# A change to a kernel

A Trainium2 kernel in raw Bass. Each change is traced through the code before it is run; then its result is given, and at the end why.

## The inputs

From the reference program:

~~~python
kernel_name = 'mk_rec_standalone_d1_rec_r8_705aee'
_drawn_inputs = setup_inputs
def setup_inputs(seed: int=0):
    np.random.seed(seed)
    _w = jnp.asarray
    def _rec_inputs():
        import jax
        import jax.numpy as jnp
        _rk = jax.random.key(seed)
        r_input = jax.random.randint(jax.random.fold_in(_rk, 1), (512, 200), 23, 149997, jnp.int32)
        return r_input
    r_input = _rec_inputs()
    def _L0_rec_setup():
        import jax, jax.numpy as jnp
        import numpy as np
        NTOKEN = 18750
        NINP = 64
        NHID = 2 * NINP
        NEDGE = 300000
        B, L = (64, 200)
        def gcn_conv(x, W, b, src, dst, n):
            h = x @ W
            deg = jnp.zeros((n,), h.dtype).at[dst].add(1.0) + 1.0
            dinv = jax.lax.rsqrt(deg)
            norm = dinv[src] * dinv[dst]
            agg = jax.ops.segment_sum(h[src] * norm[:, None], dst, num_segments=n)
            return agg + h * (dinv * dinv)[:, None] + b
        key = jax.random.key(seed)
        ks = jax.random.split(key, 8)
        def xavier(k, shape):
            scale = (2.0 / (shape[0] + shape[1])) ** 0.5
            return scale * jax.random.normal(k, shape, jnp.float32)
        emb = xavier(ks[0], (NTOKEN, NINP)).at[0].set(0.0)
        W1 = xavier(ks[1], (NINP, NHID))
        b1 = jnp.zeros((NHID,), jnp.float32)
        W2 = xavier(ks[2], (NHID, NINP))
        b2 = jnp.zeros((NINP,), jnp.float32)
        edge_index = jax.random.randint(ks[3], (2, NEDGE), 0, NTOKEN, dtype=jnp.int32).astype(jnp.int64)
        inp = jax.random.randint(ks[4], (B, L), 0, NTOKEN, dtype=jnp.int32).astype(jnp.int64)
        input_timestamp = jax.random.randint(ks[5], (B, L), 0, 37500, dtype=jnp.int32).astype(jnp.int64)
        return {'emb': emb, 'W1': W1, 'b1': b1, 'W2': W2, 'b2': b2, 'input': inp, 'input_timestamp': input_timestamp, 'edge_index': edge_index}
    _L0_rec_all = _L0_rec_setup()
    _L0_rec_in = {k: v for k, v in _L0_rec_all.items() if k in ('emb', 'W1', 'b1', 'W2', 'b2', 'input_timestamp', 'edge_index')}
    del _L0_rec_all
    return {'r_input': r_input, 'L0_rec_emb': _L0_rec_in['emb'], 'L0_rec_W1': _L0_rec_in['W1'], 'L0_rec_b1': _L0_rec_in['b1'], 'L0_rec_W2': _L0_rec_in['W2'], 'L0_rec_b2': _L0_rec_in['b2'], 'L0_rec_input_timestamp': _L0_rec_in['input_timestamp'], 'L0_rec_edge_index': _L0_rec_in['edge_index']}
def setup_inputs(seed=0):
    import zlib
    import numpy as np
    out = dict(_drawn_inputs(seed))
    spreads = {'L0_rec_b1': (0.0, 0.1), 'L0_rec_b2': (0.0, 0.1)}
    factors = {'L0_rec_emb': 8.0, 'L0_rec_W1': 8.0}
    for name, (base, spread) in spreads.items():
        noise = np.random.default_rng([zlib.crc32(name.encode()), seed]).standard_normal(out[name].shape)
        drawn = base * np.exp(spread * noise) if base else spread * noise
        out[name] = jnp.asarray(drawn.astype(out[name].dtype))
    for name, factor in factors.items():
        out[name] = (out[name] * factor).astype(out[name].dtype)
    return out
~~~

## The kernel

This version passes the check below. Parts that the changes do not touch are left out, as marked.

~~~python
import struct
from contextlib import ExitStack
import concourse.bass as bass
from concourse import mybir
ALU = mybir.AluOpType
ACT = mybir.ActivationFunctionType
AX = mybir.AxisListType
F32 = mybir.dt.float32
BF16 = mybir.dt.bfloat16
I32 = mybir.dt.int32
I16 = mybir.dt.int16
P = 128
NODES, F, HID, EDGES = 18750, 64, 128, 300000
# ... lines 14 to 23 left out
BLOCKS = -(-NODES // P)
BB = 8
NBATCH = 19
PADB = BB * NBATCH
FULLB = NODES // P
TAIL = NODES - FULLB * P
PARTS = 3
ROW = PARTS * F
ARENA = 260 * ROW
CHUNKS, SB = 5, 16
COLS = (1 << SB) // P
ALL = CHUNKS * COLS
FOUR = 4 * COLS
ROWS = ALL // P
EC = 2352
EFULL = EDGES // P
EREST = EDGES - EFULL * P
ECOLS = EFULL + 2
NOWHERE = 19000
NOSRC = 32767
# ... lines 44 to 53 stand in the diff
ROOM, QROW = 32, 64
SEEN = 3 * QROW
UNIT, OU = 4, 64
PER_Q = (QROW - ROOM) // UNIT
PER_CELL = WIN * PER_Q
HALF_U = OU // 2
OT = 2 * SPE
BT = 8
HB = BT // 2
NB = -(-ST // BT)
# ... lines 64 to 69 left out
DEEP = 3
# ... lines 71 to 81 left out
NROWS = BLOCKS * P
# ... lines 83 to 96 left out
def gcn_program(nc, r_input, emb, w1, b1, w2, b2, edges, out):
# ... lines 98 to 100 left out
    over = nc.dram_tensor("over", (GT * P, PER_CELL), F32, kind="Internal").ap()
    table1 = nc.dram_tensor("table1", (BLOCKS * P, ROW), BF16, kind="Internal").ap()
# ... lines 103 to 105 left out
    with ctx:
        def sb(name, shape, dt):
            return ctx.enter_context(nc.sbuf_tensor(name, shape, dt))
        def sem(name):
            return ctx.enter_context(nc.semaphore(name))
        arena = sb("arena", [P, ARENA], BF16)
        xtab = arena[:, 0:PADB * ROW]
        xtab4 = xtab.rearrange("p (b a f) -> p b a f", a=PARTS, f=F)
        acc = arena[:, PADB * ROW:PADB * ROW + 2 * PADB * F].bitcast(F32)
        acc3 = acc.rearrange("p (b f) -> p b f", f=F)
# ... lines 116 to 152 left out
        iorep = sb("iorep", [P, BLOCKS, TT], BF16)
        oh = sb("oh", [P, max(BLOCK_BUFS * BLOCKS * HH, DEEP * BT * SUP * P)], BF16)
        grow_t = sb("grow_t", [P, max(STEP_BUFS * P * HH, DEEP * BT * ROW)], BF16)
        steps_oh = grow_t[:, 0:STEP_BUFS * P * HH].rearrange("p (s e) -> p s e", s=STEP_BUFS)
        block_oh = oh[:, 0:BLOCK_BUFS * BLOCKS * HH].rearrange("p (s e) -> p s e", s=BLOCK_BUFS)
# ... lines 158 to 164 left out
        res = sb("res", [P, 2, BB * F], F32)
        zt = res
# ... lines 167 to 194 left out
        dinv = sb("dinv", [P, PADB], F32)
        deg = sb("deg", [P, PADB], F32)
        nwt = sb("nwt", [P, PADB], F32)
        diff = sb("diff", [P, P], F32)
        stepsum = sb("stepsum", [P, PADB], F32)
        colf = sb("colf", [P, P], F32)
        rowf = sb("rowf", [P, 1], F32)
        ident = sb("ident", [P, P], F32)
        ident_h = sb("ident_h", [P, P], BF16)
        ones = sb("ones", [P, P], BF16)
        onesf = sb("onesf", [P, P], F32)
        minus_h = onesf[:, 0:P // 2].bitcast(BF16)
        zero = sb("zero", [P, BLOCKS], BF16)
# ... lines 208 to 214 left out
        w12 = sb("w12", [P, P], F32)
# ... lines 216 to 227 left out
        lrow = sb("lrow", [P, F], F32)
        fill = res[:, :, :].rearrange("p n f -> p (n f)")[:, 0:FILL * F]
        xblk = stepsum[:, :]
        xsrc = sb("xsrc", [P, 1], I32)
        xdsf = sb("xdsf", [P, 1], F32)
        xoh = diff[:, 0:P // 2].bitcast(BF16)
        xends = sb("xends", [1, 2], F32)
        xends_i = sb("xends_i", [1, 2], I32)
# ... lines 236 to 241 stand in the diff
        w_in = sem("w_in")
        req_in = sem("req_in")
        iotas = sem("iotas")
        const = sem("const")
        hist_oh = sem("hist_oh")
        hist_mm = sem("hist_mm")
        hist_steps = sem("hist_steps")
        hist_lanes = sem("hist_lanes")
        nlo_ready = sem("nlo_ready")
        counted = sem("counted")
        step = sem("step")
        deg_steps = sem("deg_steps")
        deg_ready = sem("deg_ready")
        root = sem("root")
        scaled = sem("scaled")
        hi_done = sem("hi_done")
        mid_done = sem("mid_done")
        lo_done = sem("lo_done")
# ... lines 260 to 309 left out
        x_oh = sem("x_oh")
        x_mm = sem("x_mm")
        x_chain = sem("x_chain")
        held = sem("held")
        setup_mm = sem("setup_mm")
        w_turned = sem("w_turned")
        w_made = sem("w_made")
        node_tr = sem("node_tr")
# ... lines 318 to 323 stand in the diff
        unit_hi = sem("unit_hi")
        unit_res = sem("unit_res")
        unit_mid = sem("unit_mid")
        unit_lo = sem("unit_lo")
        tab1_out = [sem(f"tab1_out{n}") for n in range(UR)]
        tab_in = [sem(f"tab_in{n}") for n in range(4)]
        x_sums = sem("x_sums")
        x_out = sem("x_out")
# ... lines 332 to 344 left out
        PIECES = [(0, 37), (37, 74), (74, 110), (110, BLOCKS)]
        steps = []
        turns = []
        done, cur, other = 0, k_b, k_a
        CUT = 3 * COLS
        def cut_last():
            what, stride, src, dst, before, wide, cut = steps[-1]
            assert what == "exchange" and stride < COLS
            steps[-1] = (what, stride, src, dst, before, wide, CUT)
            return done + (0 if cut else 2)
        for k in range(1, SB + 1):
# ... lines 356 to 358 left out
            for bit in range(k - 1, -1, -1):
# ... lines 360 to 364 left out
                if fresh:
                    done = cut_last()
                    turns.append((done, cur, CHUNKS))
# ... lines 368 to 372 left out
        for k in range(SB + 1, SB + 4):
            done = cut_last()
            turns.append((done, cur, CHUNKS if k == SB + 1 else 4))
# ... lines 376 to 391 left out
            turns.append((done, cur, wide // COLS))
# ... lines 393 to 400 left out
        TURNED = [sum(t[2] for t in turns[:n]) for n in range(len(turns) + 1)]
        HALVES_AT, upto = [], AT_ONCE
        for i, what in enumerate(steps):
            n = PER_TURN if what[0] in ("from_l", "from_t", "units") else PER_STEP[i % len(PER_STEP)]
            HALVES_AT.append(range(min(upto, HALVES), min(upto + n, HALVES)))
            upto += n
        TURN_STEP = [i for i, what in enumerate(steps) if what[0] in ("from_l", "from_t", "units")]
        BUILT = [HALVES_AT[i].start for i in TURN_STEP]
        LAST_TURN = BUILT.index(HALVES)
# ... lines 410 to 439 left out
        LATE = [sl for sl in range(SPE) if close_batch(sl) - 2 < LISTED]
# ... lines 441 to 460 left out
        PLAN, MINI = zip(*(planned(layer) for layer in range(2)))
        ITEMS = [[item for now in plan for item in now] for plan in PLAN]
# ... lines 463 to 538 left out
        def bank_plan(layer):
            last = {bank: (0, 0, ("half", -1)) for bank in (0, 1, 4, 5, 6, 7)}
# ... lines 541 to 543 left out
            def take(j, who, until):
                nonlocal count
                bank = min((b for b in last if last[b][1] <= j), key=lambda b: last[b][0])
# ... lines 547 to 559 left out
        HALF_BANK, GUEST_BANK = zip(*(bank_plan(layer) for layer in range(2)))
        GUEST_BANK[0][("turn", 0)] = (7, None)
        def b3(x):
            return x.rearrange("p (b f) -> p b f", f=F)
# ... lines 564 to 572 left out
        def _(sp):
# ... lines 574 to 582 left out
            sp.dma_start(b2r[:, :], b2.rearrange("(a f) -> a f", a=1).to_broadcast([P, F])).then_inc(w_in, 16)
# ... lines 584 to 588 left out
            sp.dma_start(acc3[:, 0:FULLB, :], emb[0:FULLB * P, :].rearrange("(b p) f -> p b f", p=P)).then_inc(emb_in, 16)
            sp.dma_start(acc3[0:TAIL, FULLB, :], emb[FULLB * P:NODES, :]).then_inc(emb_in, 16)
            for g in range(NBATCH):
                sp.wait_ge(lo_done, g + 1)
                sp.dma_start(table[g * BB * P:(g + 1) * BB * P, :].rearrange("(b p) f -> p b f", p=P),
                             xtab[:, g * BB * ROW:(g + 1) * BB * ROW].rearrange("p (b f) -> p b f", f=ROW)).then_inc(tab_out, 16)
# ... lines 595 to 615 left out
            def unit_out(layer, u, b, n):
# ... lines 617 to 620 left out
                else:
                    sp.wait_ge(unit_x, NU + u + 1)
                    sp.wait_ge(tab1_out[u % UR], rows_out(u, u % UR))
                    for b1, n1, row in stores(b, n):
                        sp.dma_start(nodes[row:row + n1 * P, :].rearrange("(b p) f -> p b f", p=P),
                                     acc3[:, b1:b1 + n1, :]).then_inc(tab1_out[u % UR], 16)
            rows = out.rearrange("a b f -> (a b) f").rearrange("(p r t) f -> p r (t f)", p=P, t=FILL)
            def fill_part(i):
                if i == 0:
                    sp.wait_ge(tab1_out[LAST_UNIT % UR], rows_out(LAST_UNIT + 1, LAST_UNIT % UR))
                    sp.dma_start(lrow[:, :], nodes[LAST_AT:LAST_AT + 1, :].to_broadcast([P, F])).then_inc(last_in, 16)
# ... lines 632 to 634 left out
            def sources_in(layer, p):
# ... lines 636 to 639 left out
                sp.dma_start(srow[:, p % SBUFS, 0:n * P],
                             srel[p * BT:p * BT + n, :].rearrange("t e -> (t e)").rearrange("(a x) -> a x", a=1)
                             .to_broadcast([P, n * P])).then_inc(srow_in[p % SBUFS], 16)
# ... lines 643 to 673 left out
        def _(pool):
# ... lines 675 to 747 left out
            for layer in range(2):
                rows_of = (table, table1)[layer]
                if layer == 0:
                    pool.wait_ge(tab_out, 16 * NBATCH)
# ... lines 752 to 755 left out
                for half, what, n, q in ISSUED[layer]:
# ... lines 757 to 770 left out
                    else:
# ... lines 772 to 774 left out
                        kind, blk, part = ITEMS[layer][n]
# ... lines 776 to 791 left out
                with pool.If(many >= 1):
# ... lines 793 to 808 left out
                    else:
                        for b, n, rows in NODE_ROWS:
                            pool.dma_start(nodes[rows:rows + n * P, :].rearrange("(b p) f -> p b f", p=P),
                                           acc3[:, b:b + n, :]).then_inc(x_out, 16)
                        pool.wait_ge(x_out, X_ROWS)
                        pool.dma_start(fill.rearrange("p (t f) -> p t f", f=F),
                                       nodes[LAST_AT:LAST_AT + 1, :].unsqueeze(1).to_broadcast([P, FILL, F])).then_inc(x_out, 16)
                        pool.wait_ge(x_out, X_ROWS + 16)
                        pool.dma_start(result.rearrange("(p r t) f -> p r (t f)", p=P, t=FILL),
                                       fill.unsqueeze(1).to_broadcast([P, RT // FILL, FILL * F])).then_inc(x_out, 16)
                        pool.wait_ge(x_out, X_ROWS + 32)
                        pool.sem_inc(round_done, 1)
                        with pool.Fori(0, RCOLS // ROUND) as r:
                            pool.wait_ge(out_idx, r + 1)
                            pool.sem_inc(held, 1)
                            for t in range(ROUND):
                                pool.indirect_dma_start(
                                    out=acc[:, t * F:(t + 1) * F], out_offset=None, in_=nodes,
                                    in_offset=bass.IndirectOffsetOnAxis(ap=oidx[:, 0, t:t + 1], axis=0)).then_inc(gathered[t // OG], 16)
                            for q in range(QG):
                                pool.wait_ge(gathered[q], (r + 1) * (16 * OG) + 16 * ring_used(2, q))
                                pool.sem_inc(held, 1)
                                for t in range(q * OG, (q + 1) * OG):
                                    pool.indirect_dma_start(
                                        out=result, out_offset=bass.IndirectOffsetOnAxis(ap=oidx[:, 1, t:t + 1], axis=0),
                                        in_=acc[:, t * F:(t + 1) * F], in_offset=None,
# ... lines 835 to 842 left out
        def _(act):
            act.wait_ge(setup_mm, 1)
            act.wait_ge(w_in, 64)
            act.activation(w1t[:, 0:F], psum[6][:, 0:F], ACT.Copy).then_inc(w_turned, 1)
            act.activation(w1t[:, F:2 * F], psum[6][:, 0:F], ACT.Copy).then_inc(w_turned, 1)
            act.activation(b1r[:, :], b1r[:, :], ACT.Copy, scale=b1s[:, 0:1]).then_inc(w_turned, 1)
            act.wait_ge(setup_mm, 3)
            act.activation(w12[0:F, 0:F], psum[5][0:F, 0:F], ACT.Copy).then_inc(w_made, 1)
            act.activation(w12[F:2 * F, F:2 * F], psum[5][F:2 * F, 0:F], ACT.Copy).then_inc(w_made, 1)
            act.activation(c12[:, :], psum[4][:, 0:F], ACT.Copy).then_inc(w_made, 1)
            act.wait_ge(nlo_ready, 1)
            act.activation(first_sign[:, :], nlo[:, 0:1], ACT.Sign)
            def lanes(lo, up):
                for s, n in enumerate(LANES_BY_ACT):
                    if lo <= n < up:
                        if s >= STEP_BUFS:
                            act.wait_ge(hist_mm, LANES_BY_ACT[s - STEP_BUFS] + 1)
                        for t in range(HH):
# ... lines 861 to 885 stand in the diff
            for what, k, src, dst, before, wide, cut in steps:
                if what in ("from_l", "from_t", "units"):
                    lanes(lanes_before(n_turn - 1) if n_turn else 0, lanes_before(n_turn))
                    if what != "from_l":
                        for c in range(turns[n_turn][2]):
                            to = dst[:, c * COLS:(c + 1) * COLS]
                            if k == SB + 1 and c == 4:
                                to = k_e[:, :]
                            if what == "units" and k == SB + 3 and c:
                                to = turns[n_turn][1][:, c * COLS:(c + 1) * COLS]
# ... lines 896 to 902 stand in the diff
                    weigh_after(n_turn)
                    n_turn += 1
            for n in (1, 3):
                act.wait_ge(lead_mm, n + 1)
                act.activation(v_row[:, n * COLS:(n + 1) * COLS], psum[n][:, :], ACT.Copy).then_inc(lead_act, 1)
            def rank(g, half):
                span = slice(half * TILES // 2, (half + 1) * TILES // 2)
                n = (g - 1) * 2 + half
# ... lines 911 to 919 left out
            for layer in range(2):
                for j in range(NB + LAG):
                    if j < NB:
                        act.wait_ge(ymm, layer * NB + j + 1 - DEEP + FREE)
                        for h in range(HB):
                            act.wait_ge(gmm, HB * layer * NB + HB * j + h + 1)
                            act.activation(grow[:, (layer * NB + j) % DEEP, h * 2 * ROW:(h + 1) * 2 * ROW],
                                           psum[HALF_BANK[layer][HB * j + h][0]][:, 0:2 * ROW],
                                           ACT.Copy).then_inc(evac, 1)
                    if layer and j == FILL_FROM - 3:
                        act.wait_ge(last_in, 16)
                        act.activation(fill.rearrange("p (t f) -> p t f", f=F), lrow[:, :].unsqueeze(1).to_broadcast([P, FILL, F]),
                                       ACT.Copy).then_inc(fill_ready, 1)
                    if layer == 0 and 1 <= j < RANKED:
                        rank(EARLY + (j - 1) // 2, (j - 1) % 2)
                    if layer == 0:
                        for u, b, n in units_at(0, j - 3):
# ... lines 937 to 939 left out
                            act.activation(xpart[:, u % UR, 0:n, 0, :], acc3[:, b:b + n, :], ACT.Copy).then_inc(unit_hi, 1)
                        for u, b, n in units_at(0, j - 5):
                            act.wait_ge(unit_res, u + 1)
                            act.activation(xpart[:, u % UR, 0:n, 1, :], b3(xres[:, u % UR, 0:n * F]), ACT.Copy).then_inc(unit_mid, 1)
        @block.tensor
        def _(pe):
# ... lines 946 to 950 left out
            pe.transpose(psum[6][:, 0:F], w1s[:, :], ident[0:F, 0:F]).then_inc(setup_mm, 1)
            pe.wait_ge(w_turned, 3)
            pe.matmul(psum[5][:, 0:F], w1t[:, :], w2s[:, :], start=True, stop=True).then_inc(setup_mm, 1)
            pe.matmul(psum[4][:, 0:F], b1r[:, :], w2s[:, :], start=True, stop=True).then_inc(setup_mm, 1)
            def count_half(n):
                blk = block_oh[:, n % BLOCK_BUFS, :].rearrange("p (s j t) -> p s j t", s=HH // TT, t=TT)
                pe.wait_ge(hist_oh, n + 1)
                if n in LANES_BY_DVE:
                    s = LANES_BY_DVE.index(n)
                    lane = lane_oh[:, s % LANE_BUFS, :].rearrange("p (s j t) -> p s j t", s=HH // TT, t=TT)
                    pe.wait_ge(hist_lanes, s + 1)
                else:
                    s = LANES_BY_ACT.index(n)
# ... lines 964 to 1014 stand in the diff
                if EV[n][1]:
                    pe.wait_ge(ev_act, EV[n][1])
                for c in range(units):
                    if c * COLS == CUT:
                        pe.wait_ge(k_stage, ready)
                    for q in range(COLS // P):
# ... lines 1021 to 1030 stand in the diff
            for c in range(CHUNKS):
                for q in range(4):
                    for h in range(2):
                        mm = pe.matmul(psum[c][:, q * P:(q + 1) * P], lead_h[:, h, 4 * c + q:4 * c + q + 1].to_broadcast([P, P]),
                                       ident_h[:, :], start=(h == 0), stop=(h == 1))
                mm.then_inc(lead_mm, 1)
            def turn_cells(g):
                pe.wait_ge(rel_ready, g + 1)
                bank, before = GUEST_BANK[0][("turn", g)]
                if g:
                    bank_free(*before)
                pe.transpose(psum[bank][:, 0:P], turn_row[:, g % 2, :], ident[:, :]).then_inc(cell_tr, 1)
# ... lines 1043 to 1055 left out
            for layer in range(2):
                tab_seen = [0]
                def table_to(blk):
                    while layer and tab_seen[0] < len(PIECES) and blk >= (PIECES[tab_seen[0] - 1][1] if tab_seen[0] else 0):
# ... lines 1060 to 1062 left out
                for i, item in enumerate(ITEMS[layer]):
                    out_of[item] = i % OHRING
                place = {item: i for i, item in enumerate(ITEMS[layer])}
                def gather(j, t):
                    c = j * BT + t
                    w = c % CELLS
                    table_to(min(w * WIN + WIN, BLOCKS) - 1)
                    bank = psum[HALF_BANK[layer][HB * j + t // 2][0]]
                    for q in range(WIN):
                        mm = pe.matmul(bank[q * ROOM:(q + 1) * ROOM, t % 2 * ROW:(t % 2 + 1) * ROW],
                                       s_oh[:, j % SBUFS, t * P + q * ROOM:t * P + (q + 1) * ROOM],
                                       xtab[:, (w * WIN + q) * ROW:(w * WIN + q + 1) * ROW], start=True, stop=True)
                    if t % 2:
                        mm.then_inc(gmm, 1)
                def sums(sl, k):
                    return py[sl % 2][:, k * ROW:(k + 1) * ROW]
                def own_rows(sl):
                    b = first_block(sl)
                    table_to(min(b + SUP, BLOCKS) - 1)
# ... lines 1082 to 1086 left out
                def surplus(j):
                    mini = []
                    for item in PLAN[layer][j]:
                        kind, blk, n = item
                        if kind == "o":
                            u = rows_in(item)
                            for k in range(SUP):
                                mm = pe.matmul(sums(blk, k), ooh[:, out_of[item], k * P:(k + 1) * P], zring[:, u, :],
                                               start=False, stop=False)
                            mm.then_inc(zmm, 1)
                        else:
                            mini.append(item)
                    if mini:
                        pe.wait_ge(flag_ready, 1)
                        bank, before = GUEST_BANK[layer][("mini", LATE.index(MINI[layer][j]))]
                        bank_free(*before)
                        pt = psum[bank]
                        ring = [rows_in(item) for item in mini]
                        for k in range(SUP):
                            for n, u in enumerate(ring):
                                mm = pe.matmul(pt[:, k * ROW:(k + 1) * ROW], ooh[:, out_of[mini[n]], k * P:(k + 1) * P], zring[:, u, :],
                                               start=(n == 0), stop=(n == 1))
                                if k == SUP - 1:
                                    mm.then_inc(zmm, 1)
                def scatter(j, t):
# ... lines 1112 to 1117 left out
                    for k in range(SUP):
                        mm = pe.matmul(sums(sl, k), dwin[:, (layer * NB + j) % DEEP, t, k * P:(k + 1) * P],
                                       grow[:, (layer * NB + j) % DEEP, t * ROW:(t + 1) * ROW],
                                       start=False, stop=(w == CELLS - 1 and k == SUP - 1))
                    if t == BT - 1 or c == ST - 1:
                        mm.then_inc(ymm, 1)
# ... lines 1124 to 1132 left out
                for j in range(NB):
                    pe.wait_ge(d_ready, layer * NB + j + 1)
                    if layer == 0:
# ... lines 1136 to 1138 left out
                        if j == OVER_AT:
                            pe.wait_ge(o_ready, 1)
                            pe.wait_ge(targets_ready, GT)
                            bank, before = GUEST_BANK[0][("over", 0)]
                            bank_free(*before)
                            for h in range(2):
                                mm = pe.transpose(psum[bank][:, h * SPE:(h + 1) * SPE], o_keys[0:SPE, h * P:(h + 1) * P], ident[0:SPE, 0:SPE])
                            mm.then_inc(o_tr, 1)
                        if j == FLAG_AT:
                            pe.wait_ge(bad_ready, 1)
                            pe.wait_ge(o_sources, 1)
                            bank, before = GUEST_BANK[0][("flag", 0)]
                            bank_free(*before)
                            pe.matmul(psum[bank][:, 0:1], ones[:, :], bad_h[:, :], start=True, stop=True).then_inc(bad_mm, 1)
# ... lines 1153 to 1163 left out
                with pe.If(many >= 1):
                    pe.wait_ge(x_keys, 16 * (layer + 1))
                    for c in range(CHUNKS):
                        for q in range(4):
                            mm = pe.transpose(psum[c][:, q * P:(q + 1) * P], k_a[:, c * COLS + q * P:c * COLS + (q + 1) * P], ident[:, :])
                        mm.then_inc(x_turn, 1)
                    with pe.Fori(0, ALL) as t:
                        pe.wait_ge(x_idx, t + (layer * ALL + 1))
                        pe.transpose(psum[7][0:1, 0:P], xdsf[:, 0:1], ident[:, :]).then_inc(x_tr, 1)
# ... lines 1173 to 1177 left out
                        with pe.Fori(0, s + 1) as j:
                            visits.add()
                            pe.wait_ge(x_oh, visits.value())
                            for a in range(PARTS):
                                mm = pe.matmul(psum[6][:, 0:F], xoh, zring[:, 0, a * F:(a + 1) * F],
                                               start=(a == 0), stop=(a == PARTS - 1))
                            mm.then_inc(x_mm, 1)
# ... lines 1185 to 1187 left out
        def _(dve):
# ... lines 1189 to 1192 left out
            def note(ins):
                at[0] += 1
                ins.then_inc(step, 1)
            def link(ins):
                at[0] += 1
                ins.then_inc(step, 1)
                dve.wait_ge(step, at[0])
            def compared(to, d, m, n):
                return dve.tensor_tensor(to.rearrange("p (s j t) -> p s j t", s=HH // TT, t=TT),
                                         iorep[:, 0:m, :].unsqueeze(1).to_broadcast([P, HH // TT, m, TT]),
                                         d[:, n * HH:(n + 1) * HH].rearrange("p (s t) -> p s t", t=TT).unsqueeze(2)
                                         .to_broadcast([P, HH // TT, m, TT]), ALU.is_equal)
            def one_hots(n):
                if n >= BLOCK_BUFS:
                    dve.wait_ge(hist_mm, n - BLOCK_BUFS + 1)
                compared(block_oh[:, n % BLOCK_BUFS, :], dhi, BLOCKS, n).then_inc(hist_oh, 1)
                if n in LANES_BY_DVE:
                    s = LANES_BY_DVE.index(n)
                    if s >= LANE_BUFS:
                        dve.wait_ge(hist_mm, LANES_BY_DVE[s - LANE_BUFS] + 1)
# ... lines 1213 to 1215 left out
            dve.memset(acc[:, FULLB * F:], 0.0)
# ... lines 1217 to 1220 left out
            dve.memset(zero[:, :], 0.0)
            dve.memset(w12[:, :], 0.0)
            dve.memset(ones[:, :], 1.0)
            dve.memset(onesf[:, :], 1.0)
            dve.memset(deg[:, :], 1.0)
# ... lines 1226 to 1231 left out
            link(dve.tensor_scalar(ident[:, :], colf[:, :], rowf[:, 0:1], None, ALU.is_equal))
            link(dve.tensor_copy(ident_h[:, :], ident[:, :]))
            dve.tensor_tensor(diff[:, 1:P], ident[:, 1:P], ident[:, 0:P - 1], ALU.subtract)
            link(dve.tensor_tensor(diff[:, 0:1], ident[:, 0:1], ident[:, P - 1:P], ALU.add))
# ... lines 1236 to 1243 left out
            note(dve.tensor_scalar(minus[:, :], bound[:, :], -1.0, 0.5, ALU.mult, ALU.add))
# ... lines 1245 to 1247 left out
            note(dve.tensor_scalar(lowest[:, :], lowest[:, :], 16, None, ALU.logical_shift_left))
# ... lines 1249 to 1260 left out
            for n in range(AT_ONCE // 2):
# ... lines 1262 to 1265 left out
            made = k_b[:, 0:ECOLS]
# ... lines 1267 to 1271 left out
            link(dve.scalar_tensor_tensor(out=made.bitcast(I32), in0=srce, scalar=9, in1=key_b,
                                          op0=ALU.logical_shift_left, op1=ALU.bitwise_or))
            link(dve.tensor_copy(k_b[:, ECOLS:ALL], k_b[:, ECOLS - 1:ECOLS].to_broadcast([P, ALL - ECOLS])))
            dve.wait_ge(iotas, 4 + SB - 6)
            link(dve.tensor_scalar(sgn_t[:, 6, :], sgn_t[:, 6, :], odd[:, 0:1], None, ALU.add))
            for sgn in (sgn_t[:, 6:7, :], sgn_l):
                link(dve.tensor_scalar(sgn[:, :, :], sgn[:, :, :], 1.0, -2.0, ALU.is_equal, ALU.mult))
                link(dve.tensor_scalar(sgn[:, :, :], sgn[:, :, :], 1.0, None, ALU.add))
            for n in range(AT_ONCE // 2, AT_ONCE):
# ... lines 1281 to 1290 stand in the diff
                    link(dve.scalar_tensor_tensor(out=deg[:, 0:BLOCKS], in0=psum[6][:, 0:BLOCKS], scalar=0.5, in1=deg[:, 0:BLOCKS],
                                                  op0=ALU.mult, op1=ALU.add))
                    dve.sem_inc(deg_ready, 1)
                    note(dve.tensor_scalar(xblk, it_i[:, 0:PADB], float(P), None, ALU.mult))
                if i == 4:
                    dve.wait_ge(root, 1)
                    link(dve.reciprocal(dinv[:, :], nwt[:, :]))
                    link(dve.tensor_tensor(nwt[:, :], dinv[:, :], dinv[:, :], ALU.mult))
                    link(dve.tensor_tensor(nwt[:, :], nwt[:, :], deg[:, :], ALU.mult))
                    link(dve.tensor_scalar(nwt[:, :], nwt[:, :], -0.5, 1.5, ALU.mult, ALU.add))
                    link(dve.tensor_tensor(dinv[:, :], dinv[:, :], nwt[:, :], ALU.mult))
                    note(dve.memset(dinv[:, BLOCKS:PADB], 0.0))
                    link(dve.tensor_scalar(dinv[:, FULLB:BLOCKS], rowf[:, :], float(TAIL), dinv[:, FULLB:BLOCKS], ALU.is_lt, ALU.mult))
                    dve.sem_inc(scaled, 1)
            def requests(n):
# ... lines 1306 to 1316 left out
                elif n == 2:
                    link(dve.tensor_scalar(t1.bitcast(F32), req[:, :], float(LAST), None, ALU.is_lt))
                    note(dve.tensor_scalar(pbase[:, :], rowf[:, :], float(RT), None, ALU.mult))
# ... lines 1320 to 1324 left out
                elif n == RND1:
# ... lines 1326 to 1331 left out
                    note(dve.tensor_scalar(bad[:, BAD_REQ:BAD_REQ + 1], top8[:, 0:1], 0.0, None, ALU.is_gt))
# ... lines 1333 to 1336 left out
            n_turn, came = 0, None
            for i, (what, k, src, dst, before, wide, cut) in enumerate(steps):
# ... lines 1339 to 1343 left out
                if what == "sign":
                    a, b = (x.rearrange("p (g j) -> p g j", j=P) for x in (src, dst))
                    dve.tensor_tensor(b, a, sgn_t[:, k:k + 1, :].to_broadcast([P, ALL // P, P]), ALU.mult).then_inc(k_stage, 1)
# ... lines 1347 to 1362 left out
                else:
                    requests(n_turn)
                    n_turn += 1
                    def came(c0, c1, n=n_turn - 1, k=k, dst=dst, rows=what == "from_l"):
                        if rows:
                            for c in range(c0, c1):
                                dve.wait_ge(turned, TURNED[n] + c + 1)
                                to, sgn = dst[:, c * COLS:(c + 1) * COLS], sgn_l[:, k - 8, :]
                                if k == SB and c in (1, 3):
                                    dve.scalar_tensor_tensor(out=to, in0=psum[c][:, 0:COLS], scalar=-1.0, in1=sgn,
                                                             op0=ALU.mult, op1=ALU.mult).then_inc(ev_dve, 1)
                                else:
                                    dve.tensor_tensor(to, psum[c][:, 0:COLS], sgn, ALU.mult).then_inc(ev_dve, 1)
# ... lines 1376 to 1378 left out
                    if not cut:
                        dve.wait_ge(ev_act, EV[n_turn][1])
# ... lines 1381 to 1389 left out
            dve.wait_ge(lo_done, NBATCH)
# ... lines 1391 to 1513 left out
            def prepare(j):
# ... lines 1515 to 1532 left out
                if j == OVER_AT + 2:
# ... lines 1534 to 1536 left out
                    to, low8, none = sidx[:, :], k_e[:, 0:OT].bitcast(I32), k_e[:, OT:2 * OT]
# ... lines 1538 to 1550 left out
            for layer in range(2):
# ... lines 1552 to 1561 left out
                def late_out(sl):
                    pt = psum[GUEST_BANK[0][("mini", LATE.index(sl))][0]]
                    b = first_block(sl)
                    dve.wait_ge(zmm, RING + max(i for i, item in enumerate(ITEMS[0]) if item[:2] == ("m", sl)) + 1)
# ... lines 1566 to 1576 left out
                def units_step(j):
                    for u, b, n in units_at(layer, j - 1):
# ... lines 1579 to 1584 left out
                        for blk in range(b, b + n):
                            made = dve.scalar_tensor_tensor(out=acc3[:, blk, :], in0=acc3[:, blk, :], scalar=dinv[:, blk:blk + 1],
                                                            in1=add[:, :], op0=ALU.mult, op1=ALU.add)
                        made.then_inc(unit_x if layer else unit_sum, 1)
                    if layer:
                        return
                    for u, b, n in units_at(layer, j - 2):
                        dve.wait_ge(unit_sum, u + 1)
                        dve.tensor_tensor(acc3[:, b:b + n, :], acc3[:, b:b + n, :],
                                          dinv[:, b:b + n].unsqueeze(2).to_broadcast([P, n, F]), ALU.mult).then_inc(unit_x, 1)
# ... lines 1595 to 1609 left out
                def item_one_hot(item):
                    kind, blk, n = item
# ... lines 1612 to 1616 left out
                for j in range(NB):
# ... lines 1618 to 1621 left out
                    for c in range(j * BT, min((j + 1) * BT, ST)):
                        made = dve.tensor_scalar(dwin[:, (layer * NB + j) % DEEP, c % BT, :], io_h[:, :], dl[:, c:c + 1], None, ALU.is_equal)
                    made.then_inc(d_ready, 1)
# ... lines 1625 to 1635 left out
                with dve.If(many >= 1):
# ... lines 1637 to 1658 left out
                    for c in range(CHUNKS):
# ... lines 1660 to 1662 left out
                        to = k_b[:, c * COLS:(c + 1) * COLS]
# ... lines 1664 to 1674 left out
                    with dve.Fori(0, ALL) as t:
# ... lines 1676 to 1687 left out
                        first = dve.value_load(xends_i[0:1, 0:1], min_val=0, max_val=PADB - 1)
# ... lines 1689 to 1750 left out
~~~

## The check

Each version is built for the chip and then run in the instruction-level simulator with its race detector on. The run must end, and the outputs must be finite and agree with the reference within bounds. A version can fail by a data race, a semaphore race, a deadlock, NaN or inf, wrong values, a read of memory that it has not written, or a refusal by the build. The simulator fills memory that was never written with NaN and refuses most reads of bytes that still belong to an earlier tile. The race detector takes semaphore waits and drains, with what follows from them, as order. Queue order serves between TensorE's matmuls and transposes, except in the row-tile case below; on another engine it does not order a compute instruction's write after an earlier compute instruction's read, whatever the distance. It also counts as data races, when nothing orders them, two engines on one PSUM bank and 32-partition quadrant, reads included; two matmuls from different row tiles of one tiling mode into one bank and quadrant; and two Pool instructions in which different Q7 cores both read or both write the same 16 partitions, the cores being counted from each operand's start partition. A wait on an engine's compute instruction covers its earlier compute instructions. Most reads of SBUF or PSUM bytes last written under another tensor's name are refused, padding included.

## Change 1, to the kernel above

~~~diff
--- before.py
+++ after.py
@@ -44,10 +44,10 @@
 HH = 8
 TT = 2
 HALVES = EC // HH
-LANES_BY_DVE = [n for n in range(HALVES) if n % 6 == 5]
-LANES_BY_ACT = [n for n in range(HALVES) if n % 6 != 5]
+LANES_BY_DVE = [n for n in range(HALVES) if n % 5 == 4]
+LANES_BY_ACT = [n for n in range(HALVES) if n % 5 != 4]
 BLOCK_BUFS, LANE_BUFS, STEP_BUFS = 5, 2, 4
-AT_ONCE, PER_STEP, PER_TURN = 8, (2, 2, 2, 1), 2
+AT_ONCE, PER_STEP, PER_TURN = 8, (2,), 1
 SUP, SPE, WIN = 2, 74, 4
 CELLS = 37
 ST = SPE * CELLS
@@ -236,6 +236,7 @@
         xspan = sb("xspan", [1, 1], I32)
         psum = [ctx.enter_context(nc.psum_tensor(f"ps{i}", [P, 512], F32)) for i in range(8)]
         py = psum[2:4]
+        by_steps, by_lanes = psum[7][:, 0:BLOCKS], psum[7][:, 256:256 + BLOCKS]
         emb_in = sem("emb_in")
         dst_in = sem("dst_in")
         src_in = sem("src_in")
@@ -318,6 +319,7 @@
         node_zt = sem("node_zt")
         node_mm = sem("node_mm")
         node_x = sem("node_x")
+        node_h = sem("node_h")
         rest_mm = sem("rest_mm")
         unit_sum = sem("unit_sum")
         unit_x = sem("unit_x")
@@ -861,25 +863,35 @@
                             last_step = act.activation(steps_oh[:, s % STEP_BUFS, t * P:(t + 1) * P], colf[:, :], ACT.Sign,
                                                        bias=nlo[:, n * HH + t:n * HH + t + 1])
                         last_step.then_inc(hist_steps, 1)
+            def node_products(n):
+                if n < NBATCH:
+                    act.wait_ge(node_tr, n + 1)
+                    act.activation(zt[:, n % 2, :], psum[5][:, :], ACT.Copy).then_inc(node_zt, 1)
+                if n:
+                    act.wait_ge(node_mm, n)
+                    act.activation(acc[:, (n - 1) * BB * F:n * BB * F], psum[6][:, :], ACT.Copy).then_inc(node_h, 1)
+            def mid_and_low(g):
+                parts = xtab4[:, g * BB:(g + 1) * BB, :, :]
+                act.wait_ge(rest_mm, 2 * g + 1)
+                act.activation(parts[:, :, 1, :], b3(psum[5 + g % 2][:, :]), ACT.Copy).then_inc(mid_done, 1)
+                act.wait_ge(rest_mm, 2 * g + 2)
+                act.activation(parts[:, :, 2, :], b3(psum[5 + g % 2][:, :]), ACT.Copy).then_inc(lo_done, 1)
             def weigh(g):
-                blocks = range(g * BB, (g + 1) * BB)
                 parts = xtab4[:, g * BB:(g + 1) * BB, :, :]
-                act.wait_ge(node_tr, g + 1)
-                act.activation(zt[:, g % 2, :], psum[5][:, :], ACT.Copy).then_inc(node_zt, 1)
-                act.wait_ge(node_mm, g + 1)
-                for q, blk in enumerate(blocks):
-                    made = act.activation(acc3[:, blk, :], psum[6][:, q * F:(q + 1) * F], ACT.Copy, scale=dinv[:, blk:blk + 1])
+                act.wait_ge(node_h, g + 1)
+                for blk in range(g * BB, (g + 1) * BB):
+                    made = act.activation(acc3[:, blk, :], acc3[:, blk, :], ACT.Copy, scale=dinv[:, blk:blk + 1])
                 made.then_inc(node_x, 1)
                 act.wait_ge(node_x, g + 1)
                 act.activation(parts[:, :, 0, :], acc3[:, g * BB:(g + 1) * BB, :], ACT.Copy).then_inc(hi_done, 1)
-                act.wait_ge(rest_mm, 2 * g + 1)
-                act.activation(parts[:, :, 1, :], b3(psum[5][:, :]), ACT.Copy).then_inc(mid_done, 1)
-                act.wait_ge(rest_mm, 2 * g + 2)
-                act.activation(parts[:, :, 2, :], b3(psum[6][:, :]), ACT.Copy).then_inc(lo_done, 1)
+                if g:
+                    mid_and_low(g - 1)
             def weigh_after(n):
                 for g in range(NBATCH):
                     if AFTER[g] == n:
                         weigh(g)
+                if n == len(turns) - 1:
+                    mid_and_low(NBATCH - 1)
             def lanes_before(n):
                 return HALVES if n >= LAST_TURN else BUILT[n] - 1
             n_turn = 0
@@ -896,7 +908,10 @@
                             act.wait_ge(turned, TURNED[n_turn] + c + 1)
                             sign = float(SIGNS[k][c]) if what == "units" else 1.0
                             act.activation(to, psum[c][:, 0:COLS], ACT.Copy, scale=sign).then_inc(ev_act, 1)
+                    if n_turn <= LAST_TURN:
+                        node_products(n_turn)
                     if n_turn == LAST_TURN:
+                        node_products(NBATCH)
                         act.wait_ge(deg_ready, 1)
                         act.activation(nwt[:, :], deg[:, :], ACT.Sqrt).then_inc(root, 1)
                         act.wait_ge(scaled, 1)
@@ -964,51 +979,57 @@
                     stp = steps_oh[:, s % STEP_BUFS, :].rearrange("p (t j) -> p t j", j=P)
                     pe.wait_ge(hist_steps, s + 1)
                 for t in range(HH):
-                    one, bank = (lane[:, t // TT, :, t % TT], psum[7]) if n in LANES_BY_DVE else (stp[:, t, :], psum[5])
-                    mm = pe.matmul(bank[:, 0:BLOCKS], one, blk[:, t // TT, :, t % TT], start=False, stop=False)
+                    one, to = (lane[:, t // TT, :, t % TT], by_lanes) if n in LANES_BY_DVE else (stp[:, t, :], by_steps)
+                    mm = pe.matmul(to, one, blk[:, t // TT, :, t % TT], start=False, stop=False)
                 mm.then_inc(hist_mm, 1)
-            def count_end(bank):
-                pe.matmul(bank[:, 0:BLOCKS], ones[:, :], zero[:, :], start=False, stop=True).then_inc(counted, 1)
-            def count_start(bank):
-                pe.matmul(bank[:, 0:BLOCKS], ones[:, :], zero[:, :], start=True, stop=False)
+            def count_edge(first, last):
+                return pe.matmul(psum[7][:, :], ones[:, :], zero[:, 0:1].to_broadcast([P, 512]), start=first, stop=last)
             pe.wait_ge(w_made, 3)
             pe.wait_ge(hist_oh, 1)
-            count_start(psum[5])
-            count_start(psum[7])
+            count_edge(True, False)
             def halves_before(n):
                 return HALVES if n >= LAST_TURN else max(BUILT[n] - 3, 0)
             def degrees():
                 pe.wait_ge(deg_steps, 1)
                 pe.matmul(psum[6][:, 0:BLOCKS], diff[:, :], stepsum[:, 0:BLOCKS], start=True, stop=True).then_inc(setup_mm, 1)
+            def node_products(n):
+                if n:
+                    pe.wait_ge(node_zt, n)
+                    if n > 1:
+                        pe.wait_ge(node_h, n - 1)
+                    for q in range(BB // 2):
+                        mm = pe.matmul(psum[6][:, q * P:(q + 1) * P], zt[:, (n - 1) % 2, q * P:(q + 1) * P], w12[:, :], start=True, stop=True)
+                    mm.then_inc(node_mm, 1)
+                if n < NBATCH:
+                    x = acc[:, n * BB * F:(n + 1) * BB * F]
+                    if n == 0:
+                        pe.wait_ge(emb_in, 32)
+                    for q in range(BB // 2):
+                        mm = pe.transpose(psum[5][:, q * P:(q + 1) * P], x[:, q * P:(q + 1) * P], ident[:, :])
+                    mm.then_inc(node_tr, 1)
+            def less_mid(g):
+                pe.wait_ge(mid_done, g + 1)
+                pe.matmul(b3(psum[5 + g % 2][:, :]), minus_h, xtab4[:, g * BB:(g + 1) * BB, 1, :], start=False, stop=True).then_inc(rest_mm, 1)
             def weigh(g):
-                x = acc[:, g * BB * F:(g + 1) * BB * F]
-                parts = xtab4[:, g * BB:(g + 1) * BB, :, :]
                 if g:
-                    pe.wait_ge(lo_done, g)
-                for q in range(BB // 2):
-                    mm = pe.transpose(psum[5][:, q * P:(q + 1) * P], x[:, q * P:(q + 1) * P], ident[:, :])
-                mm.then_inc(node_tr, 1)
-                pe.wait_ge(node_zt, g + 1)
-                for q in range(BB // 2):
-                    mm = pe.matmul(psum[6][:, q * P:(q + 1) * P], zt[:, g % 2, q * P:(q + 1) * P], w12[:, :], start=True, stop=True)
-                mm.then_inc(node_mm, 1)
+                    less_mid(g - 1)
+                if g > 1:
+                    pe.wait_ge(lo_done, g - 1)
+                pe.wait_ge(node_x, g + 1)
+                pe.matmul(psum[5 + g % 2][:, :], ident[:, :], acc[:, g * BB * F:(g + 1) * BB * F], start=True, stop=False)
                 pe.wait_ge(hi_done, g + 1)
-                pe.matmul(psum[5][:, :], ident[:, :], x, start=True, stop=False)
-                pe.matmul(b3(psum[5][:, :]), minus_h, parts[:, :, 0, :], start=False, stop=True).then_inc(rest_mm, 1)
-                pe.wait_ge(mid_done, g + 1)
-                pe.matmul(psum[6][:, :], ident[:, :], x, start=True, stop=False)
-                pe.matmul(b3(psum[6][:, :]), minus_h, parts[:, :, 0, :], start=False, stop=False)
-                pe.matmul(b3(psum[6][:, :]), minus_h, parts[:, :, 1, :], start=False, stop=True).then_inc(rest_mm, 1)
+                pe.matmul(b3(psum[5 + g % 2][:, :]), minus_h, xtab4[:, g * BB:(g + 1) * BB, 0, :], start=False, stop=True).then_inc(rest_mm, 1)
             def weigh_after(n):
                 for g in range(NBATCH):
                     if AFTER[g] == n:
                         weigh(g)
+                if n == len(turns) - 1:
+                    less_mid(NBATCH - 1)
             for n, (ready, src, units) in enumerate(turns):
                 for h in range(halves_before(n - 1) if n else 0, halves_before(n)):
                     count_half(h)
                 if n == LAST_TURN:
-                    count_end(psum[5])
-                    count_end(psum[7])
+                    count_edge(False, True).then_inc(counted, 1)
                 pe.wait_ge(k_stage, ready - 2)
                 if EV[n][0]:
                     pe.wait_ge(ev_dve, EV[n][0])
@@ -1021,10 +1042,12 @@
                         mm = pe.transpose(psum[c][:, q * P:(q + 1) * P],
                                           src[:, c * COLS + q * P:c * COLS + (q + 1) * P], ident[:, :])
                     mm.then_inc(turned, 1)
+                if n <= LAST_TURN:
+                    node_products(n)
                 if n == LAST_TURN:
+                    assert n + 1 == NBATCH
+                    node_products(NBATCH)
                     degrees()
-                    pe.wait_ge(emb_in, 32)
-                    pe.wait_ge(scaled, 1)
                 weigh_after(n)
             pe.wait_ge(ev_act, EV[-1][1])
             pe.wait_ge(lead_ready, 1)
@@ -1281,10 +1304,10 @@
                 one_hots(n)
             def deg_step(i):
                 if i == 0:
-                    dve.wait_ge(counted, 2)
-                    link(dve.tensor_copy(stepsum[:, 0:BLOCKS], psum[5][:, 0:BLOCKS]))
+                    dve.wait_ge(counted, 1)
+                    link(dve.tensor_copy(stepsum[:, 0:BLOCKS], by_steps))
                     dve.sem_inc(deg_steps, 1)
-                    note(dve.tensor_scalar(deg[:, 0:BLOCKS], psum[7][:, 0:BLOCKS], 1.0, None, ALU.add))
+                    note(dve.tensor_scalar(deg[:, 0:BLOCKS], by_lanes, 1.0, None, ALU.add))
                     link(dve.tensor_scalar(minus_h, ident[:, :], -1.0, None, ALU.mult))
                 if i == 2:
                     dve.wait_ge(setup_mm, 4)
~~~

### Trace

1. The hunks in order.
- Constants: lane halves move to `n % 5 == 4`, and `PER_STEP`/`PER_TURN` become `(2,)`/1.
- `by_steps` and `by_lanes` become psum[7] columns 0:147 and 256:403.
- New semaphore `node_h`.
- ACT: `node_products`, `mid_and_low` and a smaller `weigh`. `zt`, `acc`, psum[5] and psum[6] are touched.
- ACT turn loop: `node_products(n_turn)` up to LAST_TURN, then `node_products(NBATCH)` before `deg_ready`.
- PE: one `count_edge` over psum[7], `node_products` on psum[5]/[6], `less_mid`, and `weigh` on bank 5 + g%2. The `lo_done` wait becomes g-1.
- PE turn loop: `node_products(NBATCH)`, then `degrees()`. The late `emb_in` and `scaled` waits are gone.
- DVE: `counted` 1 instead of 2, with reads of psum[7].

2. Do two histograms fit one bank? The opening `count_edge(True, False)` covers 512 fp32 columns, exactly 2 KiB, with `start=True`. It clears the bits once, writes zeros and sets every bit. Each half then accumulates with `start=False` into columns 0:147 or 256:403, which are disjoint. The closing edge adds zero everywhere. The Trainium skill's PSUM page states that one first-matmul clear covers the whole bank and later writes add where bits are set, so neither group loses its sum. `zero[:, 0:1]` is written by a memset, and its broadcast is an ordinary moving operand. DVE reads the bank after `counted` 1, which the closing matmul raises. PE matmuls complete in order. This one closes.

3. Are `by_steps` and `by_lanes` chosen consistently? DVE-made lanes go to `by_lanes`, which is used as `deg = by_lanes + 1`. Sign steps go to `by_steps`, which reaches `deg` through `diff` at scale 0.5. These are the former roles of psum[7] and psum[5].

4. LAST_TURN against `assert n + 1 == NBATCH`. NBATCH is 19, so LAST_TURN has to be 18. There are 294 halves, starting at 8, with 2 per ordinary step and 1 per turn. The step list is partly left out. If phases 8 to 16 take two turns each, turn 18 opens k = 17, and by then 8 + 2*136 + 18 = 298 halves are due from exchanges alone, so it is late enough. Whether turn 17 already reaches 294 depends on the number of `sign` steps: 8 + 2*129 + 17 = 283 without them. Six or more would reach 294 early and trip the assertion. The deciding lines are left out, so this remains a secondary risk.

5. Node products, first trips. At n=0, PE waits `emb_in` 32 and transposes batch 0 into psum[5], giving `node_tr` 1. ACT waits 1, copies into zt slot 0 and raises `node_zt` 1. At n=1, PE waits `node_zt` 1, writes product 0 to psum[6] (`node_mm` 1), then transposes batch 1 into psum[5]. The earlier read of psum[5] is covered by `node_zt` 1. ACT copies batch 1 into slot 1, waits `node_mm` 1, and writes acc batch 0 (`node_h` 1). The original acc batch 0 was read before `node_tr` 1. The setup reads of psum[5] and psum[6] are behind `w_made` 3.

6. Middle trip, n=9. PE waits `node_zt` 9 and `node_h` 8. Product 7 has therefore left psum[6] before product 8 is written. ACT's write of zt slot 1 at n=9 follows its own wait for `node_mm` 8, which is product 7, the last reader of that slot. Both reuses close.

7. Last trip, taking LAST_TURN as 18. PE `node_products(18)` writes product 17 and transposes batch 18. PE `node_products(19)` waits `node_zt` 19 and `node_h` 18, writes product 18 over all 512 columns of psum[6], and raises `node_mm` 19. The very next PE lines are `degrees()`: `pe.wait_ge(deg_steps, 1)`, then a matmul into `psum[6][:, 0:BLOCKS]` with `start=True`. Has ACT finished reading product 18 by then? That read is `act.wait_ge(node_mm, 19)` followed by the copy from `psum[6][:, :]`, which raises `node_h` 19. No PE wait for `node_h` 19 stands between the two.

8. Could `deg_steps` carry that order? DVE raises it after `counted` 1 and a copy of `by_steps`. `counted` is raised by PE before the turn's transposes. If DVE also waits for turn 18's `ev_act`, those ACT copies come earlier in ACT's stream than `node_products(18)` and `(19)`, so covering them does not cover the later read. After its node read ACT waits for `deg_ready`, which DVE gives only after reading the result of `degrees()`, so nothing later on ACT can be involved either. A DVE wait on `node_h` would have to sit in unseen lines, and none is printed.

9. The consequence: on psum[6], all four quadrants, ACT reads 512 columns while PE may write columns 0:147. The PSUM page says two engines on one bank and quadrant at once raise a collision. The data can also be overwritten with degree sums before the copy, damaging blocks 144 and 145 and part of 146. The race detector reports the unordered pair whatever the timing.

10. The remaining places. `weigh(0)` writes psum[5] after `node_x` 1, which follows `scaled`, hence DVE's read of psum[6] and the write of `minus_h`. `weigh(1)` uses psum[6], ordered the same way. `weigh(2)` waits `lo_done` 1 before retaking psum[5]. `less_mid(0)` waits `mid_done` 1 before adding onto psum[5], and ACT waits `rest_mm` 2 before the low part. The `rest_mm` order is high(0), mid(0), high(1), mid(1). But ACT runs `mid_and_low(0)` after `hi_done` 2 while PE issues `less_mid(0)` before `weigh(1)`: PE needs `mid_done` 1, ACT gives that after raising `hi_done` 2 from `node_x`, and ACT's part does not depend on PE's `weigh(1)`. There is no cycle. Is `rest_mm` unambiguous? PE is its only incrementer, in order.

11. Weighed: the handover of psum[6] from product 18 to `degrees()` has no wait, and the detector would meet it on every schedule. The assertion on LAST_TURN would come earlier, at build, but it rests on unseen step counts. The forecast is a data race on psum[6] between PE's degree matmul and ACT's copy of the last node product.

Verdict before the run: it fails with a data race (chance of passing: 6 in 100).

### Result

The version failed with a data race.

~~~text
PsumBankConflict: PSUM bank conflict (core 0): Activation READ(ps6) and the earlier PE WRITE(ps6) both use PSUM bank 6, partitions 0-31, and nothing orders them: the earlier instruction is PE instruction #2890 and engine Activation is only synchronized with PE instructions through #2889.
Prior Instruction I-19487 :  PE Matmult wait:S[deg_steps]>=1 out=[dt.float32@ps6_set:[[512, 128], [1, 147]]] in=[dt.float32@stepsum_set:[[152, 128], [1, 147]], dt.float32@diff_set:[[128, 128], [1, 128]]] start_tensor_calc=True stop_tensor_calc=True tile_size=(128, 128) tile_position=(0, 0)  update:S[setup_mm]++1
Current Instruction I-8931 : ACT Activation wait:S[node_mm]>=19 out=[dt.float32@arena_set+23808:[[24960, 128], [1, 512]]] in=[dt.float32@ps6_set:[[512, 128], [1, 512]], 0, 1, 0] func=ActivationFunctionType.Copy  update:S[node_h]++1
~~~

## Trying a fix

Step 7 found it: I-19487, PE #2890, is the `degrees()` matmul, and I-8931 is the ACT copy of product 18, whose `node_mm` 19 reaches only #2889. The repair must make PE wait for `node_h` 19, that is `NBATCH`, before retaking psum[6].

~~~diff
--- before.py
+++ after.py
@@ -991,4 +991,5 @@
                 return HALVES if n >= LAST_TURN else max(BUILT[n] - 3, 0)
             def degrees():
+                pe.wait_ge(node_h, NBATCH)
                 pe.wait_ge(deg_steps, 1)
                 pe.matmul(psum[6][:, 0:BLOCKS], diff[:, :], stepsum[:, 0:BLOCKS], start=True, stop=True).then_inc(setup_mm, 1)
~~~

`node_h` 19 is raised by the conflicting copy itself, so the degree matmul then follows that read. ACT needs only `node_zt`, `node_tr` and `node_mm` counts which PE has raised before `degrees()`, so the wait closes no cycle. The run reached `node_mm` 19, so the LAST_TURN assertion held. The remaining risk is a fault hidden behind this one, in the staggered `weigh` or in left-out lines; the printed handovers of banks 5 and 6 close. Chance of passing: 85 in 100.

The patched version stopped with an error in the simulator.

~~~text
RuntimeError: I-19494: start=False matmul into ps5 outside an open accumulation group in that PSUM bank (none started, already stopped, or the data belongs to another group): missing start=True?
~~~

### A second try, on top of the first

The first fault is gone: the run passes `degrees()`, and a second fault that it hid now shows. I-19494 is a `start=False` matmul into ps5, a bank whose group is closed. `weigh(0)` opens psum[5] with `ident` times `acc` and ends with the high part, `stop=True`. `less_mid(0)`, added by the change, then subtracts the mid part into that bank with `start=False`. Odd batches meet the same in psum[6]. This repair gives the mid subtraction an open group. Leaving the high group open would have ACT read an unfinished group, so `less_mid` instead starts its own, rebuilding `acc` less high less mid as the former low part did. Alternating banks and staggered order stay.

~~~diff
--- before.py
+++ after.py
@@ -1011,4 +1011,6 @@
             def less_mid(g):
                 pe.wait_ge(mid_done, g + 1)
+                pe.matmul(psum[5 + g % 2][:, :], ident[:, :], acc[:, g * BB * F:(g + 1) * BB * F], start=True, stop=False)
+                pe.matmul(b3(psum[5 + g % 2][:, :]), minus_h, xtab4[:, g * BB:(g + 1) * BB, 0, :], start=False, stop=False)
                 pe.matmul(b3(psum[5 + g % 2][:, :]), minus_h, xtab4[:, g * BB:(g + 1) * BB, 1, :], start=False, stop=True).then_inc(rest_mm, 1)
             def weigh(g):
~~~

Each read of bank 5 or 6 now follows a closed group. The restart overwrites the mid part only after `mid_done` g + 1, so ACT has read it; `acc` and the high part were already awaited by `node_x` and `hi_done`. `rest_mm` still rises once per call. The sums keep the order of the kernel before the change. What remains is a fault in left-out lines after the last batch, where `lo_done` 19 reaches PE only through DVE. Chance of passing: 86 in 100.

The patched version passed the check.

The last run confirms both patches together, and the run with the first patch alone got past `degrees()`; nothing was run on a chip. The wait cures the race. The restarted group forms the same sum and only satisfies the simulator's group rule. The restart gives up the change's in-place mid subtraction: two more matmuls per batch, as many as before the change. Leaving the high group open was not tried; the hardware allows a synchronised read in the middle of a group. "The repair must make PE wait" is too strong: a free bank would also do. ACT does not need `node_zt`; it raises it. What carries `lo_done` 19 to PE rests on left-out lines, so "only through DVE" is not shown.

## Why change 1 failed

The check's PSUM bank rule decides the first fault. Before the change node products came after `scaled`, so no copy was pending at `degrees()`. The second rule is the simulator's: here a `start=False` matmul needs an open group; formerly each part began its own.

On a chip the Trainium skill's PSUM page says overlapping accesses raise PSUM_COLLISION, while `last_mm` has no effect, so the late subtraction would still add.

The trace in hindsight. The forecast was right, by the true cause. Step 7 decided it, and step 8 ruled out `deg_steps` as a carrier of the order. Recounted: product 18 covers blocks 144 to 151, and 147 columns are two blocks of 64 plus 19 columns of block 146, as step 9 says.

Step 4 rested on left-out lines for the step list. The build settles that doubt: `assert n + 1 == NBATCH` held. Step 8 left open an unseen DVE wait; the message shows that nothing gave the order.

Step 10 missed the second fault. It checked the waits around `less_mid(0)` and accepted "adding onto psum[5]", without setting its `start=False` against the `stop=True` that ends `weigh(0)`. The patched version restarts that group.

To carry over. When work is moved ahead of an existing write to the same PSUM bank and quadrant, check that the write is ordered after the evacuation of the last trip, since waits inside the loop may cover only the trip before it. When a sum is continued later, check also that its group is still open, as the simulator demanded here.
